# A change to a kernel

A Trainium2 kernel in raw Bass for eight cores. Each change is traced through the code before it is run; then its result is given, and at the end why.

## The inputs

The reference program's inputs, by name, type and shape, before any split over the cores:

~~~text
x: float32 [2, 1024, 256]
cond_1024: float32 [2, 256]
L0_cond_W: float32 [512, 512]
L0_cond_W_b: float32 [512]
L0_cond_U: float32 [512, 256]
L0_cond_U_b: float32 [256]
L0_attn_Wq: float32 [1024, 128]
L0_attn_Wk: float32 [256, 128]
L0_attn_Wv: float32 [256, 128]
L0_attn_Wo: float32 [256, 1024]
L0_attn_q_phase_angle: float32 [16]
L0_attn_alibi_log_slopes: float32 [16]
L0_cond2_W1: float32 [256, 256]
L0_cond2_b1: float32 [256]
L0_cond2_W2: float32 [256, 256]
L0_cond2_b2: float32 [256]
L0_ffn_Wg: float32 [8, 256]
L0_ffn_bg: float32 [8]
L0_ffn_W1: float32 [8, 64, 256]
L0_ffn_W2: float32 [8, 256, 64]
~~~

## The kernel

This version passes the check below. Parts that the changes do not touch are left out, as marked.

~~~python
from contextlib import ExitStack
import concourse.bass as bass
import numpy as np
from concourse import mybir
F32 = mybir.dt.float32
F16 = mybir.dt.float16
U32 = mybir.dt.uint32
I32 = mybir.dt.int32
ACT = mybir.ActivationFunctionType
ALU = mybir.AluOpType
AX = mybir.AxisListType
P = 128
B, T, D = 2, 1024, 256
CORES = 8
STRIPES = CORES // B
ROWS = T // STRIPES
KT = D // P
G3 = 3 * D
GT = G3 // P
WSCALE = 64.0
STEPS = 16
CHUNKS = T // STEPS
QUAD = 4
# ... lines 24 to 29 left out
HEADS, GROUPS, HD = 16, 4, 64
REP = HEADS // GROUPS
INNER = HEADS * HD
IC = INNER // P
NB = T // P
KEY_CHUNKS = P // STEPS
# ... lines 36 to 46 left out
EXPERTS, RANK = 8, 64
ER = EXPERTS * RANK
MT = ER // P
QB = ROWS // P
FFN_SCALE = 2.0
TOK, POS = 0, 1
# ... lines 53 to 57 left out
def build(nc, ins, out):
    with ExitStack() as ctx:
        def sb(name, shape, dt=F32):
            return ctx.enter_context(nc.sbuf_tensor(name, shape, dt))
        kept = Kept()
        kept.ident = sb("ident", [P, P])
        kept.ident16, kept.ident_less = sb("ident16", [P, P], F16), sb("ident_less", [P, P], F16)
        kept.big_ident, kept.ident_by_key = sb("big_ident", [P, P], F16), sb("ident_by_key", [P, P], F16)
        kept.hist_hi, kept.hist_lo = (sb(name, [P, KT, NB, STEPS, KEY_CHUNKS], F16) for name in ("hist_hi", "hist_lo"))
        kept.stripe_is = sb("stripe_is", [P, STRIPES])
        kept.x_rows = sb("x_rows", [P, KT, ROWS])
        kept.wq_hi, kept.wq_lo = sb("wq_hi", [P, INNER], F16), sb("wq_lo", [P, INNER], F16)
        kept.wkv_hi, kept.wkv_lo = sb("wkv_hi", [P, 2, GROUPS * HD], F16), sb("wkv_lo", [P, 2, GROUPS * HD], F16)
        kept.woT_hi, kept.woT_lo = sb("woT_hi", [P, IC, D], F16), sb("woT_lo", [P, IC, D], F16)
        kept.w1_hi, kept.w1_lo = sb("w1_hi", [P, KT, ER], F16), sb("w1_lo", [P, KT, ER], F16)
        kept.wg_hi, kept.wg_lo = sb("wg_hi", [P, KT, EXPERTS], F16), sb("wg_lo", [P, KT, EXPERTS], F16)
        kept.w2T_hi, kept.w2T_lo = sb("w2T_hi", [P, MT, D], F16), sb("w2T_lo", [P, MT, D], F16)
        kept.bg_wide = sb("bg_wide", [P, EXPERTS])
        kept.gate = sb("gate", [P, KT])
        kept.spread = sb("spread", [64, ER], F16)
        kept.expert_no = sb("expert_no", [P, EXPERTS])
        kept.mask_q = sb("mask_q", [P, P], F16)
        kept.mask_k = sb("mask_k", [P, QW], F16)
        kept.wo_raw, kept.w1_raw, kept.w2_raw = sb("wo_raw", [P, IC, D]), sb("w1_raw", [P, KT, ER]), sb("w2_raw", [P, MT, D])
        kept.wg_raw = sb("wg_raw", [P, KT, EXPERTS])
        kept.select = sb("select", [P, STRIPES, P], F16)
        kept.q_a = sb("q_a", [P, GROUPS, NB, REP, QW], F16)
        kept.k_a = sb("k_a", [P, GROUPS, T], F16)
        kept.v_hi, kept.v_lo = sb("v_hi", [P, NB, GROUPS, 2 * HD], F16), sb("v_lo", [P, NB, GROUPS, 2 * HD], F16)
# ... lines 87 to 93 left out
        def _(sp):
            recurrence.sync(sp)
            sp.sem_inc(loaded, 1)
# ... lines 97 to 117 left out
def gru_phase(nc, ctx, sems, ins, kept):
    def sb(name, shape, dt=F32):
        return ctx.enter_context(nc.sbuf_tensor(name, shape, dt))
    def sem(name):
        return sems.enter_context(nc.semaphore(name))
    w_hi, w_lo = sb("w_hi", [P, 2 * KT, G3], F16), sb("w_lo", [P, 2 * KT, G3], F16)
    bias = sb("bias", [P, GT])
    scaled_bias = sb("scaled_bias", [P, GT])
# ... lines 126 to 152 left out
    table_out = sb("table_out", [P, 1])
    beginning = ExitStack()
    def early_sb(name, shape, dt=F32):
        return beginning.enter_context(nc.sbuf_tensor(name, shape, dt))
# ... lines 157 to 185 left out
    banks = [ctx.enter_context(nc.psum_tensor(f"gru_bank{i}", [P, 512], F32)) for i in range(8)]
    r_bank, u_bank, c_bank, cand_bank, side_bank = banks[0:2], banks[2:4], banks[4:6], banks[6], banks[7]
# ... lines 188 to 218 left out
    off_set, off_r_set, off_rh_set, off_u_set, off_z_set, off_c_set, off_kept, off_seen = (sem(name) for name in (
        "off_set", "off_r_set", "off_rh_set", "off_u_set", "off_z_set", "off_c_set", "off_kept", "off_seen"))
    verdict = {name: sem(f"verdict_{name}") for name in ("pe", "act", "dve", "pool")}
    W_PARTS = (slice(0, 2 * D), slice(2 * D, G3))
# ... lines 223 to 227 left out
    W_PIECES = [(KT * n + k, slice(D * g, D * (g + 1))) for n in range(2) for g in range(G3 // D) for k in range(KT)]
# ... lines 229 to 237 left out
    early = [(wkv_raw[:, n, :], kept.wkv_hi[:, n, :]) for n in range(2)]
    for n in range(2):
        half, cols = slice(HEADS // 2 * n, HEADS // 2 * (n + 1)), slice(512 * n, 512 * (n + 1))
        early += [(wq_turned[:, half, :, :].rearrange("p h d x -> p (h d x)"), kept.wq_hi[:, cols])]
# ... lines 242 to 246 left out
    def in_blocks(state):
        return state.rearrange("p k (b j) -> p k b j", j=KEY_CHUNKS)
# ... lines 249 to 267 left out
    def uh_number(number, s):
        return with_state(number, s) - number
    off_bank = [cand_bank, side_bank]
    layer_bank, back_bank = r_bank[1], [cand_bank, side_bank, cand_bank, u_bank[1]]
    def off_at(n):
        return off_bank[n % 2][:, :].rearrange("p (s k j) -> p s k j", s=4, k=KT)[:, n // 2 % 4, :, :]
    def quad(a, n):
        return a[:, :, QUAD * n:QUAD * (n + 1), :]
    def four_sums(bank, n):
        return bank[n % 2][:, :].rearrange("p (k q j) -> p k q j", k=KT, q=QUAD)
# ... lines 278 to 288 stand in the diff
                    one_pass()
# ... lines 290 to 295 stand in the diff
        sp.dma_start(angle[:, :], ins["angle"].broadcast_to((P, HEADS))).then_inc(angle_in, 16)
        for c in range(2):
            sp.dma_start(xT[:, :, HALF_T * c:HALF_T * (c + 1)],
                         ins["xT"].rearrange("(k p) t -> p k t", p=P)[:, :, HALF_T * c:HALF_T * (c + 1)]).then_inc(x_in[c], 16)
        sp.dma_start(kept.ident16[:, :], ins["ident16"]).then_inc(ident16_in, 16)
        for c in range(2):
            sp.wait_ge(x_in[c], 16)
        for name, at, part_in in zip(("W", "U"), W_PARTS, w_in[1]):
            sp.dma_start(w_raw[:, KT:2 * KT, at], ins[name][KT * P:2 * KT * P, :].rearrange("(k p) n -> p k n", p=P)).then_inc(part_in, 16)
        sp.dma_start(kept.ident[:, :], ins["ident"]).then_inc(ident_in, 16)
# ... lines 306 to 308 left out
        sp.dma_start(kept.stripe_is[:, :], ins["stripe_is"].broadcast_to((P, STRIPES))).then_inc(stripe_in, 16)
# ... lines 310 to 332 left out
    def run_pool(pool):
# ... lines 334 to 348 left out
        G.tensor_scalar(scaled_bias[:, :], bias[:, :], WSCALE, None, ALU.mult).then_inc(bias_set, 1)
        step(G.memset(ones[:, :], 1.0))
        def x_high(c):
            pool.wait_ge(x_in[c], 16)
            at = slice(HALF_CHUNKS * c, HALF_CHUNKS * (c + 1))
# ... lines 354 to 360 left out
        def rotation(n):
            half = slice(HEADS // 2 * n, HEADS // 2 * (n + 1))
            raw, cos_w, sin_w = wq_raw[:, half, :, :], by_head(cos[:, half], HD // 2), by_head(sin[:, half], HD // 2)
            for x, first, second, op in ((0, cos_w, sin_w, ALU.subtract), (1, sin_w, cos_w, ALU.add)):
                beside_step(6 * n + 3 * x)
                step(G.tensor_tensor(even[:, :, :], raw[:, :, :, 0], first, ALU.mult))
# ... lines 367 to 370 left out
            pool.sem_inc(rotated, 1)
        def beside_step(i):
            pool.wait_ge(fine_uh_set, min(3 + i, uh_number(PASSES - 1, 0)))
        def position_rows(j):
            g, first = divmod(2 * j, REP)
            step(G.tensor_copy(kept.q_a[64:96, g, :, first:first + 2, :],
                               slope_rest[64:96, 2 * j:2 * j + 2].rearrange("p (a h b) -> p a h b", a=1, b=1).broadcast_to((32, NB, 2, QW))))
# ... lines 378 to 393 left out
        for n in range(3):
            step(G.tensor_scalar(part[:, n, :], part[:, n, :], kept.ident[64:67, 64 + n:65 + n], None, ALU.mult))
# ... lines 396 to 404 left out
        def history():
            for q in range(STEPS):
                pool.wait_ge(hist_hi_set, q + 1)
                G.tensor_tensor(kept.hist_lo[:, :, :, q, :], in_blocks(h32[q % 2][:, :, :]), kept.hist_hi[:, :, :, q, :], ALU.subtract).then_inc(hist_lo_set, 1)
            pool.sem_inc(hist_hi_set, -STEPS)
        def weight_low(i):
# ... lines 411 to 413 left out
            else:
                pool.wait_ge(part_hi_set, i // 2 + 2)
                heads, cols = slice(4 * (i - 2), 4 * (i - 1)), slice(256 * (i - 2), 256 * (i - 1))
# ... lines 417 to 431 left out
        def sizes():
# ... lines 433 to 435 left out
            for q in range(STEPS - 1):
                pool.wait_ge(off_kept, q + 1)
                step(G.tensor_tensor(in_blocks(off_sq[:, :, :]), kept.hist_lo[:, :, :, q, :], kept.hist_lo[:, :, :, q, :], ALU.mult))
                step(G.tensor_tensor(miss_sq[:, 1, :, :], miss_sq[:, 1, :, :], off_sq[:, :, :], ALU.add))
            pool.sem_inc(off_seen, 1)
# ... lines 441 to 443 left out
    def run_act(act):
        A = nc.scalar.activation
# ... lines 446 to 455 left out
        def rough(n):
            h, m = units[n]
            act.wait_ge(xp_sums, n + 1)
            A(unit_steps(xp_hi[:, m, :, :], h), unit_sums(banks[ROUGH_BANK[n]]), ACT.Identity, bias=scaled_bias[:, m:m + 1]).then_inc(xp_hi_act, 1)
        def full(i):
            h, m = units[i]
            act.wait_ge(xp_sums, len(units) + i + 1)
            A(unit_steps(xp_lo[:, m, :, :], h), unit_sums(off_bank[i % 2]), ACT.Identity, bias=scaled_bias[:, m:m + 1]).then_inc(xp_split, 1)
# ... lines 464 to 467 left out
        A(slope[64:67, :], slope[64:67, :], ACT.Exp).then_inc(slope_exp_set, 1)
# ... lines 469 to 480 left out
        def by_key(to, of):
            blocks = of.shape[1] // P
# ... lines 483 to 514 left out
        def keep(q):
            act.wait_ge(h32_set, q + 1)
            A(kept.hist_hi[:, :, :, q, :], in_blocks(h32[q % 2][:, :, :]), ACT.Copy).then_inc(hist_hi_set, 1)
        def fine_pass(number, beside=None):
# ... lines 519 to 531 left out
            for s in range(FINE):
# ... lines 533 to 554 left out
                elif fill(full_units(number, s), 1) and beside is not None and s:
                    next(beside, None)
            if precise:
                keep_path(FINE - 1)
                fill(len(units), 2)
                act.sem_inc(r_sum, -with_state(number, last))
                for counted_up in (u_sum, c_sum_set):
                    act.sem_inc(counted_up, -fine_number(number, last))
        def scale_up(m):
            act.wait_ge(rest_set, m + 1)
            first = QUAD * m + 1
            A(rest_up[:, :, first:first + QUAD, :], quad(rest, m), ACT.Copy, scale=UP).then_inc(rest_up_set, 1)
# ... lines 567 to 589 left out
        def linear_pass(number, beside):
            before = (STEPS + 1) * number
            for l in range(STEPS + 1):
# ... lines 593 to 595 left out
                if number and l:
                    A(kept.hist_lo[:, :, :, l - 1, :], in_blocks(off_at(l)), ACT.Copy, scale=1 / UP).then_inc(off_kept, 1)
                if number == 0 and l == QUAD:
                    scale_up(QUADS - 1)
                elif l < STEPS:
                    next(beside, None)
        def one_pass():
# ... lines 603 to 613 left out
            for counted_up in (r_sum, u_sum, c_sum_set):
                act.sem_inc(counted_up, -STEPS)
        act.wait_ge(ident16_in, 16)
        A(kept.ident_less[:, :], kept.ident16[:, :], ACT.Copy, scale=-1.0).then_inc(ident_less_set, 1)
        work = preparation()
        full_done = 0
        for number in range(PASSES):
            fine_pass(number, work if number < PASSES - 1 else None)
        evaluate()
        linear_pass(0, work)
# ... lines 624 to 630 stand in the diff
            k, at = W_PIECES[i]
            if k < KT:
                dve.wait_ge(w_hi_set, 2 * KT)
            else:
                dve.wait_ge(u_hi_set, 2 * KT)
            V.scalar_tensor_tensor(out=w_lo[:, k, at], in0=w_raw[:, k, at], scalar=WSCALE, in1=w_hi[:, k, at],
                                   op0=ALU.mult, op1=ALU.subtract).then_inc(w_split, 1)
        def x_by_step(c, k):
            return xT[:, k, HALF_T * c:HALF_T * (c + 1)].rearrange("p (j l) -> p l j", l=STEPS)
# ... lines 640 to 643 left out
        def x_low(c, k):
            dve.wait_ge(x_hi_set[c], k + 1)
            at = slice(HALF_CHUNKS * c, HALF_CHUNKS * (c + 1))
            V.tensor_tensor(xT_lo[:, k, :, at], x_by_step(c, k), xT_hi[:, k, :, at], ALU.subtract).then_inc(x_split, 1)
        def rough(n):
            h, m = units[n]
            dve.wait_ge(xp_sums, n + 1)
            V.tensor_scalar(unit_steps(xp_hi[:, m, :, :], h), unit_sums(banks[ROUGH_BANK[n]]), scaled_bias[:, m:m + 1], None, ALU.add).then_inc(xp_hi_dve, 1)
        V.memset(zeros[:, :], 0.0)
        V.memset(kept.v_hi[:, :, :, HD:2 * HD], 1.0).then_inc(warm_set, 1)
        V.memset(kept.v_lo[:, :, :, HD:2 * HD], 0.0)
# ... lines 655 to 754 left out
        def third_pass():
# ... lines 756 to 790 left out
            for counted_up in (r_set, u_set):
                dve.sem_inc(counted_up, -with_state(PASSES - 1, last))
            dve.sem_inc(c_set, -fine_number(PASSES - 1, last))
# ... lines 794 to 869 left out
        def compare_off():
            ratio = (SMALL / (AGREE * UP)) ** 2
            dve.wait_ge(off_kept, STEPS)
            V.tensor_tensor(miss[:, :, 0:CHUNKS - 1], off_at(STEPS)[:, :, 0:CHUNKS - 1], ahead_of[:, :, 0:CHUNKS - 1], ALU.subtract).then_inc(compared, 1)
            dve.wait_ge(compared, 1)
            dve.wait_ge(off_seen, 1)
# ... lines 876 to 881 left out
            dve.sem_inc(compared, -3)
# ... lines 883 to 916 left out
        def compare():
# ... lines 918 to 924 left out
            dve.sem_inc(compared, -3)
        def conclude():
            dve.wait_ge(verdict["dve"], 1)
            dve.sem_inc(verdict["dve"], -1)
            V.tensor_copy(unsettled[:, :], side_bank[0:1, 0:1]).then_inc(verdict["dve"], 1)
            dve.wait_ge(verdict["dve"], 1)
            for name in ("pe", "act", "pool"):
                dve.sem_inc(verdict[name], 1)
        def last_pass():
# ... lines 934 to 936 left out
            for counted_up in (hist_lo_set, r_set, u_set, c_set, h32_set, uh32_set, t32_set, rh32_set):
                dve.sem_inc(counted_up, -STEPS)
            conclude()
        def again():
# ... lines 941 to 944 left out
            dve.sem_inc(compared, -2)
            V.tensor_tensor(t_lo[:, :, :], start[:, :, :], t_hi[:, :, :], ALU.subtract).then_inc(t_lo_set, 1)
            dve.sem_inc(t_hi_set, 1)
# ... lines 948 to 965 left out
    def run_pe(pe):
        MM = nc.tensor.matmul
        def keep_warm(count, bank=banks[0]):
            for _ in range(count):
                MM(bank[0:HD, 0:GROUPS * HD], kept.v_hi[:, 0, 0, HD:2 * HD], kept.v_hi[:, 0, :, HD:2 * HD], start=True, stop=True)
# ... lines 971 to 976 left out
        def full_unit_parts():
            for i, (h, m) in enumerate(units):
                cols, bank = slice(P * m, P * (m + 1)), unit_sums(off_bank[i % 2])
# ... lines 980 to 1011 left out
        def products(bank, l, g, of, weights, fresh=False):
# ... lines 1013 to 1098 left out
        def one_pass():
# ... lines 1100 to 1123 left out
            for counted_up in (t_hi_set, t_lo_set, rh_hi_set, rh_lo_set):
                pe.sem_inc(counted_up, -STEPS)
            for counted_up in (uh_hi_set, uh_lo_set):
                pe.sem_inc(counted_up, 1 - STEPS)
# ... lines 1128 to 1133 left out
        def four_products(bank, n, g, of, weights):
            for w in weights:
                for k in range(KT):
                    for m in range(KT):
                        mm = MM(four_sums(bank, n)[:, m, :, :], w[:, KT + k, g * D + m * P:g * D + (m + 1) * P], of[:, k, :, :],
                                start=False, stop=True, skip_group_check=True)
            return mm
        def back(n):
            for k in range(KT):
                for ident, first in ((kept.ident16, QUAD * n), (kept.ident_less, QUAD * n + 1)):
                    mm = MM(four_back(n)[:, k, :, :], ident[:, :], path[:, k, first:first + QUAD, :], start=(k == 0 and ident is kept.ident16), stop=True, skip_group_check=True)
            return mm
        def evaluate():
# ... lines 1147 to 1149 left out
            for n in range(QUADS + 1):
# ... lines 1151 to 1176 left out
                elif n < QUADS - 1:
                    pe.wait_ge(xp_split, len(units))
                    back(n).then_inc(back_sum, 1)
        def rest_products(n):
            skip = int(n == 0)
            for k in range(KT):
                for m in range(KT):
                    yield MM(four_sums(r_bank, n)[:, m, skip:, :], w_hi[:, KT + k, R * D + m * P:R * D + (m + 1) * P],
                             rest_up[:, k, QUAD * n + skip:QUAD * (n + 1), :], start=(m == k == 0), stop=True, skip_group_check=True)
        def add_off(n, part):
            return MM(off_at(n), kept.ident16[:, :], part, start=False, stop=True, skip_group_check=True)
        def linear_pass(number):
# ... lines 1189 to 1192 left out
            keep_warm(10, r_bank[1])
# ... lines 1194 to 1197 left out
            MM(off_at(0), kept.ident16[:, :], start, start=True, stop=True, skip_group_check=True).then_inc(off_sum, 1)
            products(r_bank, 0, R, start, (w_hi,)).then_inc(off_r_sum, 1)
            for l in range(STEPS):
# ... lines 1201 to 1216 left out
                if number and l:
                    pe.wait_ge(off_kept, l)
                MM(off_at(n), kept.ident16[:, :], rest_up[:, :, n, :], start=(n // 2 % 4 == 0), stop=True, skip_group_check=True)
# ... lines 1220 to 1229 left out
        def layer(w, rhs):
            for m in range(KT):
                for k in range(KT):
                    mm = MM(layer_bank[:, m:m + 1], w[:, k, P * m:P * (m + 1)], rhs[:, k:k + 1],
                            start=(m == 0 and k == 0), stop=True, skip_group_check=True)
            mm.then_inc(layer_sums, 1)
        def check():
            pe.wait_ge(counted, 1)
            pe.sem_inc(counted, -1)
            MM(side_bank[0:1, 0:1], apart[:, :], ones[:, :], start=True, stop=True).then_inc(verdict["dve"], 1)
        def last_pass():
            one_pass()
            check()
        for number in range(PASSES):
            fine_pass(number)
        take(full_parts, FULL_PARTS * len(units))
# ... lines 1246 to 1255 stand in the diff
        return ctx.enter_context(nc.sbuf_tensor(name, shape, dt))
    def sem(name):
        return sems.enter_context(nc.semaphore(f"att_{name}"))
    ident, ident16, big_ident, ident_by_key = kept.ident, kept.ident16, kept.big_ident, kept.ident_by_key
    q_a, k_a, v_hi, v_lo = kept.q_a, kept.k_a, kept.v_hi, kept.v_lo
    q_b, k_b = sb("q_b", [P, GROUPS, NB, REP, QW], F16), sb("k_b", [P, GROUPS, T], F16)
    hist_hi, hist_lo = kept.hist_hi, kept.hist_lo
    mine_hi, mine_lo = sb("mine_hi", [P, ROWS], F16), sb("mine_lo", [P, ROWS], F16)
    peak = sb("peak", [P, 2, GROUPS, NB])
    peak_late = sb("peak_late", [P, GROUPS, NB // 2])
    peak16 = sb("peak16", [P, GROUPS, NB], F16)
# ... lines 1267 to 1269 left out
    table_out = sb("att_table_out", [P, 1])
    prob_sums = [sb(f"prob_sums{i}", [P, 2, P]) for i in range(2)]
    share = [sb(f"share{i}", [P, 2, P]) for i in range(2)]
    att = sb("att", [P, IC, ROWS])
    att_hi, att_lo = sb("att_hi", [P, IC, ROWS], F16), sb("att_lo", [P, IC, ROWS], F16)
    x1T, fT = sb("x1T", [P, KT, ROWS]), sb("fT", [P, KT, ROWS])
    f_hi, f_lo = sb("f_hi", [P, KT, ROWS], F16), sb("f_lo", [P, KT, ROWS], F16)
# ... lines 1277 to 1279 left out
    first, second, either, lead, weight = (sb(name, [P, QB, EXPERTS]) for name in ("first", "second", "either", "lead", "weight"))
    LOW_ROW = 32
    weight_split16 = sb("weight_split16", [P, QB, 64], F16)
    weightT = sb("weightT", [64, ROWS], F16)
    hidden, mixed = sb("hidden", [P, QB, MT, P]), sb("mixed", [P, QB, MT, P])
    mixed_hi, mixed_lo = sb("mixed_hi", [P, QB, MT, P], F16), sb("mixed_lo", [P, QB, MT, P], F16)
    outT = sb("outT_sb", [P, KT, ROWS])
    banks = [ctx.enter_context(nc.psum_tensor(f"att_bank{i}", [P, 512], F32)) for i in range(8)]
    s_bank, m_bank, o_bank = banks[0:2], banks[2:4], [banks[4:6], banks[6:8]]
    y_bank, out_bank, h_bank, w_bank, l_bank, turn_bank = m_bank, m_bank, s_bank, o_bank[1], o_bank[0][0], o_bank[0][1]
    mine_bank = m_bank[1]
    def by_tile(bank, tiles):
        return bank[:, 0:P * tiles].rearrange("p (m q) -> p m q", m=tiles)
    mine_sums, mine_set = sem("mine_sums"), sem("mine_set")
    late_split = sem("late_split")
    LATE_PARTS = 1 + IC + 2 * KT + MT
    side_sums, side_hi, side_lo, side_copied = sem("side_sums"), sem("side_hi"), sem("side_lo"), sem("side_copied")
# ... lines 1297 to 1300 left out
    att_set, att_hi_set, att_split, last_split = sem("att_set"), sem("att_hi_set"), sem("att_split"), sem("last_split")
# ... lines 1302 to 1307 left out
    HALF_NB = NB // 2
    tiles = [(g, half, kb) for g in range(GROUPS) for half in range(2) for kb in range(HALF_NB * (half + 1))]
    PER_GROUP = len(tiles) // GROUPS
    sides = [("k", 0, 0), ("q", 0, 0), ("k", 0, 1), ("v", 0, 0), ("v", 1, 0), ("q", 1, 0), ("v", 2, 0), ("v", 3, 0),
             ("k", 1, 0), ("k", 1, 1), ("q", 2, 0), ("q", 3, 0)]
    AHEAD = 4
    SIDE_AT = {0: 4, 2: 5, 4: 6, 5: 7, 7: 8, 8: 9, 10: 10, PER_GROUP + 8: 11}
    SIDE_AT_TILE = {j: t for t, j in SIDE_AT.items()}
    SIDE_BANK = [4, 5, 6, 7, 5, 6, 7, 6, 7, 6, 7, 4]
    PARTS = {"k": 2, "q": 2, "v": 1}
    parts_before = [sum(PARTS[kind] for kind, _, _ in sides[:j]) for j in range(len(sides) + 1)]
    copies_before = [sum(kind != "v" for kind, _, _ in sides[:j]) for j in range(len(sides) + 1)]
    def bank_before(j):
        return max((i for i in range(j) if SIDE_BANK[i] == SIDE_BANK[j]), default=None)
    def needs(g, half):
        return max([sides.index(("k", g // 2, c)) for c in range(half + 1)] + [sides.index(("q", g, 0))])
    maxima = [(g, qb, c) for g in range(GROUPS) for qb in range(NB) for c in range(qb // HALF_NB + 1)]
    PER_MAX = 3 * HALF_NB
    max_before = [PER_MAX * g + n for g in range(GROUPS) for n in (0, HALF_NB)] + [len(maxima)]
    beside = [[] for _ in tiles]
    before_tiles = [("max", i) for i in range(HALF_NB)] + [("row", 0)]
    for n, count in enumerate((3, 3, 2, 0, 1, 1, 2, 1, 1, 1, 1, 1, 1, 2) + (1,) * PER_GROUP * (GROUPS - 2)):
        done = HALF_NB + sum(op == "max" for ops in beside for op, _ in ops)
        beside[n] += [("max", i) for i in range(done, done + count)]
    beside[3] += [("row", 1)]
    for g in range(1, GROUPS):
        beside[PER_GROUP * (g - 1) + (9 if g == 1 else 8)].append(("row", 2 * g))
        beside[PER_GROUP * g + 2].append(("row", 2 * g + 1))
    turns = before_tiles + [op for ops in beside for op in ops]
    HALF_USED = [HALF_NB, PER_GROUP]
    def max_width(i):
        _, qb, c = maxima[i]
        return min(HALF_T, P * (qb + 1 - HALF_NB * c))
    def first_block(t):
        _, half, kb = tiles[t]
        return max(0, kb - HALF_NB * half)
    def tile_view(buffer, t):
        return buffer[:, 0:P * (HALF_NB - first_block(t))]
    def head_view(bank):
        return bank.rearrange("p (b h i) -> p h b i", b=HALF_NB, h=REP)
# ... lines 1348 to 1355 left out
    def run_pool(pool):
        G = nc.gpsimd
        def outputs_low(g, half):
            at = slice(P * half, P * (half + 1))
# ... lines 1360 to 1362 left out
        def low_parts():
            parts = [(kept.wg_raw, kept.wg_hi, kept.wg_lo, slice(0, KT), slice(0, EXPERTS))]
            parts += [(kept.wo_raw, kept.woT_hi, kept.woT_lo, slice(c, c + 1), slice(0, D)) for c in range(IC)]
# ... lines 1366 to 1384 left out
    def run_act(act):
        A = nc.scalar.activation
        A(table_out[:, :], ident[:, 0:1], ACT.Exp)
        def side_high(j):
            kind, n, c = sides[j]
            bank = banks[SIDE_BANK[j]]
            act.wait_ge(side_sums, j + 1)
# ... lines 1392 to 1394 left out
            else:
                for e in range(2):
                    rows = bank[HD * e:HD * (e + 1), :]
                    if kind == "k":
                        A(k_a[0:HD, 2 * n + e, HALF_T * c:HALF_T * (c + 1)], rows, ACT.Copy, scale=1 / WSCALE).then_inc(side_hi, 1)
# ... lines 1400 to 1407 left out
        def pack(g, half):
            act.wait_ge(probs_used, PER_GROUP * g + HALF_USED[half])
            if g:
                act.wait_ge(share_set, 2 * (2 * (g - 1) + half + 1))
            for b in range(2):
                A(prob_sums[half][HD * b:HD * (b + 1), :, :].rearrange("p e (c i) -> p e c i", i=QW),
                  head_view(o_bank[g % 2][half][HD:P, :])[:, 2 * b:2 * b + 2, :, :], ACT.Copy).then_inc(sums_packed, 1)
        def outputs_high(g, half):
            at = slice(P * half, P * (half + 1))
            act.wait_ge(att_set, 4 * (2 * g + half + 1))
# ... lines 1418 to 1421 left out
        for t in range(len(tiles)):
# ... lines 1423 to 1428 left out
            A(tile_view(probs_hi[r], t), tile, ACT.Exp, scale=SCORE_SCALE).then_inc(probs_set, 1)
# ... lines 1430 to 1456 left out
        A(weightT[0:LOW_ROW + EXPERTS, :], turn_bank[0:LOW_ROW + EXPERTS, 0:ROWS], ACT.Copy).then_inc(weightT_set, 1)
# ... lines 1458 to 1460 left out
    def run_dve(dve):
        V = nc.vector
        V.memset(weight_split16[:, :, :], 0.0)
        dve.wait_ge(mine_sums, 1)
        for h, mine in enumerate((mine_hi, mine_lo)):
            V.tensor_copy(mine[:, :], mine_bank[:, ROWS * h:ROWS * (h + 1)]).then_inc(mine_set, 1)
        def side_low(j):
            kind, n, c = sides[j]
            bank = banks[SIDE_BANK[j]]
            at = slice(HALF_T * c, HALF_T * (c + 1))
            for e in range(PARTS[kind]):
                dve.wait_ge(side_hi, parts_before[j] + e + 1)
# ... lines 1473 to 1480 left out
                V.scalar_tensor_tensor(out=to, in0=of, scalar=1 / WSCALE, in1=high, op0=ALU.mult, op1=ALU.subtract).then_inc(side_lo, 1)
            if kind == "k":
                V.tensor_copy(k_b[HD:P, 2 * n:2 * n + 2, at], k_a[0:HD, 2 * n:2 * n + 2, at]).then_inc(side_copied, 1)
            elif kind == "q":
                V.tensor_copy(q_b[0:HD, n, :, :, :], q_a[0:HD, n, :, :, :]).then_inc(side_copied, 1)
# ... lines 1486 to 1489 left out
        def peaks(i):
            g, half = divmod(i, 2)
            blocks = slice(HALF_NB * half, HALF_NB * (half + 1))
            dve.wait_ge(peak_done, max_before[i + 1])
            if half:
                V.tensor_tensor(peak_late[:, g, :], peak[:, 0, g, blocks], peak[:, 1, g, blocks], ALU.max).then_inc(peak_joined, 1)
                dve.wait_ge(peak_joined, g + 1)
            V.tensor_scalar(peak16[:, g, blocks], peak_late[:, g, :] if half else peak[:, 0, g, blocks], -1 / PEAK_SCALE, None, ALU.mult
# ... lines 1498 to 1504 left out
        def normalize(g, half, steps=range(4)):
            no, at = 2 * g + half, slice(P * half, P * (half + 1))
            for step in steps:
# ... lines 1508 to 1514 left out
                for b in range(2):
                    V.tensor_tensor(block_view(att[HD * e:HD * (e + 1), 2 * g + b, at]), head_view(o_bank[g % 2][half][0:HD, :])[:, 2 * b + e, :, :],
                                    block_view(share[half][HD * b:HD * (b + 1), e, :]), ALU.mult).then_inc(att_set, 1)
        side_low(0)
        take(before_tiles)
        for j in range(1, AHEAD):
            side_low(j)
        for t in range(len(tiles)):
            g, n = t // PER_GROUP, t % PER_GROUP
# ... lines 1524 to 1530 left out
        def outputs_low(half):
            c, at = 2 * GROUPS - 2, slice(P * half, P * (half + 1))
            dve.wait_ge(att_hi_set, c + half + 1)
            V.tensor_tensor(att_lo[:, c:c + 2, at], att[:, c:c + 2, at], att_hi[:, c:c + 2, at], ALU.subtract).then_inc(last_split, 1)
        def residual(q):
            at = slice(P * q, P * (q + 1))
# ... lines 1537 to 1542 left out
        def gated_low(q):
            at = slice(P * q, P * (q + 1))
# ... lines 1545 to 1547 left out
        normalize(GROUPS - 1, 1)
# ... lines 1549 to 1569 left out
        for q in range(QB):
            for n, to in enumerate((first, second)):
# ... lines 1572 to 1574 left out
        V.tensor_tensor(lead[:, :, :], first[:, :, :], second[:, :, :], ALU.subtract).then_inc(router, 1)
        V.tensor_tensor(either[:, :, :], first[:, :, :], second[:, :, :], ALU.add).then_inc(router, 1)
# ... lines 1577 to 1585 left out
                        ).then_inc(weight_split, 1)
        for q in range(QB):
            dve.wait_ge(h_set, q + 1)
            dve.wait_ge(weight_sums, q + 1)
            V.tensor_tensor(mixed[:, q, :, :], by_tile(w_bank[q], MT), hidden[:, q, :, :], ALU.mult).then_inc(mixed_set, 1)
        for q in range(QB):
            dve.wait_ge(mixed_hi_set, q + 1)
            V.tensor_tensor(mixed_lo[:, q, :, :], mixed[:, q, :, :], mixed_hi[:, q, :, :], ALU.subtract).then_inc(mixed_split, 1)
        for q in range(QB):
            at = slice(P * q, P * (q + 1))
# ... lines 1596 to 1628 stand in the diff
                pe.wait_ge(*((peak_done, i + 1) if kind == "max" else (row_set, i + 1)))
            return m_bank[turn_no % 2]
        def maximum(i):
            g, qb, c = maxima[i]
            if i % PER_MAX in (0, HALF_NB):
                pe.wait_ge(side_hi, parts_before[needs(g, qb // HALF_NB) + 1])
            dst, width = bank_of(turns.index(("max", i))), max_width(i)
            masked = c == qb // HALF_NB
            mm = MM(dst[:, 0:width], q_a[0:67, g, qb, :, :].rearrange("p h i -> p (h i)"), k_a[0:67, g, HALF_T * c:HALF_T * c + width],
                    start=True, stop=True, skip_group_check=True)
            if masked:
                mm = MM(dst[:, width - P:width], big_ident[:, :], kept.mask_q[:, :], start=False, stop=True, skip_group_check=True)
            mm.then_inc(peak_sums, 1)
        def row(i):
# ... lines 1643 to 1645 left out
            for b in range(HALF_NB):
                qb = HALF_NB * half + b
                mm = MM(dst[0:1, P * b:P * (b + 1)], peak16[:, g, qb:qb + 1], ident16[:, :],
                        start=b == 0, stop=True, skip_group_check=True)
            mm.then_inc(row_turned, 1)
        def score(t):
# ... lines 1652 to 1659 left out
            keys, queries = slice(P * kb, P * (kb + 1)), slice(HALF_NB * half + first_block(t), HALF_NB * (half + 1))
            masked = kb >= HALF_NB * half
            MM(dst, k_a[0:97, g, keys], q_a[0:97, g, queries, :, :].rearrange("p b h i -> p (b h i)"), start=True, stop=False)
            mm = MM(dst, k_b[:, g, keys], q_b[:, g, queries, :, :].rearrange("p b h i -> p (b h i)"), start=False, stop=True)
            if masked:
                mm = MM(dst[:, 0:P], ident_by_key[:, :], kept.mask_k[:, :].rearrange("p (a q) -> p a q", a=1).broadcast_to((P, REP, QW)),
                        start=False, stop=True, skip_group_check=True)
            mm.then_inc(scores, 1)
        def use(t):
            g, half, kb = tiles[t]
            r = t % RING
            if t % PER_GROUP == 0 and g >= 2:
                pe.wait_ge(att_set, 8 * (g - 1))
            if g == 0 and kb % 2 == 0:
                pe.wait_ge(side_lo, parts_before[sides.index(("v", max(kb // 2, half), 0)) + 1])
            if kb == 0 and g:
                pe.wait_ge(side_lo, parts_before[max(j for j, i in enumerate(SIDE_BANK) if i == 4 + 2 * (g % 2) + half and SIDE_AT_TILE.get(j, 0) <= t) + 1])
            pe.wait_ge(probs_split, t + 1)
            dst = o_bank[g % 2][half][:, P * first_block(t):]
            for i, (p, v) in enumerate(((probs_hi, v_hi), (probs_hi, v_lo), (probs_lo, v_hi))):
                mm = MM(dst, v[:, kb, g, :], tile_view(p[r], t), start=(kb == 0 and i == 0), stop=True, skip_group_check=True)
            mm.then_inc(probs_used, 1)
        def outputs(g, q):
            at = slice(P * q, P * (q + 1))
            pe.wait_ge(*((att_split, 2 * g + q + 1) if g < GROUPS - 1 else (last_split, q + 1)))
            for m in range(KT):
                for c in (2 * g, 2 * g + 1):
                    for i, (w, a) in enumerate(((kept.woT_hi, att_hi), (kept.woT_lo, att_hi), (kept.woT_hi, att_lo))):
                        mm = MM(by_tile(y_bank[q], KT)[:, m, :], w[:, c, P * m:P * (m + 1)], a[:, c, at],
                                start=(g == 0 and m == 0 and c == 0 and i == 0), stop=True, skip_group_check=True)
            if g == GROUPS - 1:
                mm.then_inc(y_sums, 1)
        def mixture(q):
            at = slice(P * q, P * (q + 1))
            pe.wait_ge(f_split, q + 1)
            for k in range(KT):
                for n, (f, w) in enumerate(((f_hi, kept.wg_hi), (f_hi, kept.wg_lo), (f_lo, kept.wg_hi))):
                    mm = MM(l_bank[:, EXPERTS * q:EXPERTS * (q + 1)], f[:, k, at], w[:, k, :], start=(q == 0 and k == 0 and n == 0), stop=True,
                            skip_group_check=True)
            if q == QB - 1:
                mm.then_inc(logit_sums, 1)
            for m in range(MT):
                for k in range(KT):
                    for n, (w, f) in enumerate(((kept.w1_hi, f_hi), (kept.w1_lo, f_hi), (kept.w1_hi, f_lo))):
                        mm = MM(by_tile(h_bank[q], MT)[:, m, :], w[:, k, P * m:P * (m + 1)], f[:, k, at],
                                start=(m == 0 and k == 0 and n == 0), stop=True, skip_group_check=True)
            mm.then_inc(h_sums, 1)
        def take(ops):
            for op, i in ops:
                (maximum if op == "max" else row)(i)
# ... lines 1710 to 1722 stand in the diff
        take(before_tiles[-1:])
        keep_warm(8)
        side(AHEAD)
        for t in range(len(tiles)):
            g, n = t // PER_GROUP, t % PER_GROUP
            score(t)
            take(beside[t])
            if SIDE_AT.get(t, AHEAD) > AHEAD:
                side(SIDE_AT[t])
# ... lines 1732 to 1736 left out
        for g in range(GROUPS):
            outputs(g, 0)
        for g in range(GROUPS):
# ... lines 1740 to 1742 left out
        keep_warm(12, y_bank[1])
        pe.wait_ge(weight_split, 1)
        for q in range(QB):
            mm = MM(turn_bank[0:LOW_ROW + EXPERTS, P * q:P * (q + 1)], weight_split16[:, q, 0:LOW_ROW + EXPERTS], ident16[:, :],
                    start=q == 0, stop=True, skip_group_check=True)
        mm.then_inc(weight_turned, 1)
        keep_warm(4, y_bank[1])
        pe.wait_ge(weightT_set, 1)
        for q in range(QB):
            for m in range(MT):
                mm = MM(by_tile(w_bank[q], MT)[:, m, :], kept.spread[0:LOW_ROW + EXPERTS, P * m:P * (m + 1)],
                        weightT[0:LOW_ROW + EXPERTS, P * q:P * (q + 1)], start=m == 0, stop=True, skip_group_check=True)
            mm.then_inc(weight_sums, 1)
        for q in range(QB):
            if q == 0:
                keep_warm(11, y_bank[1])
            products = ((kept.w2T_hi, mixed_hi), (kept.w2T_lo, mixed_hi), (kept.w2T_hi, mixed_lo))
            pe.wait_ge(mixed_hi_set, q + 1)
            for i, (w, mix) in enumerate(products):
                if mix is mixed_lo:
                    pe.wait_ge(mixed_split, q + 1)
                for k in range(KT):
                    for m in range(MT):
                        mm = MM(by_tile(out_bank[q], KT)[:, k, :], w[:, m, P * k:P * (k + 1)], mix[:, q, m, :],
                                start=(i == 0 and k == 0 and m == 0), stop=True, skip_group_check=True)
            mm.then_inc(out_sums, 1)
    return Programs(run_sync, run_pool, run_act, run_dve, run_pe)
_INS = {"xT": (D, T), "xT_rows": (D, ROWS), "cond": (P, KT), "W": (2 * D, 2 * D), "U": (2 * D, D), "gru_bias": (P, GT),
        "angle": (1, HEADS), "log_slope": (1, HEADS), "wqT": (P, INNER), "wkT": (P, GROUPS * HD),
        "wvT": (P, GROUPS * HD), "woT": (INNER, D), "c1T": (D, D), "c2T": (D, D), "c_bias": (P, 2 * KT), "wgT": (D, EXPERTS),
        "bg": (1, EXPERTS), "w1T": (D, ER), "w2T": (ER, D),
        "ident": (P, P), "expert_no": (1, EXPERTS), "stripe_is": (1, STRIPES)}
_INS16 = {"ident16": (P, P), "big_ident": (P, P), "key_rows": (P - HD, T), "mask_q": (P, P), "mask_k": (P, QW), "spread": (64, ER)}
def build_program(nc):
    ins = {name: nc.dram_tensor(f"in_{name}", shape, F32, kind="ExternalInput").ap() for name, shape in _INS.items()}
    ins |= {name: nc.dram_tensor(f"in_{name}", shape, F16, kind="ExternalInput").ap() for name, shape in _INS16.items()}
    out = nc.dram_tensor("outT", (D, ROWS), F32, kind="ExternalOutput").ap()
    build(nc, ins, out)
def constants():
    key_rows = np.zeros((P - HD, T), np.float16)
# ... lines 1783 to 1787 left out
    return {"ident": np.eye(P, dtype=np.float32), "ident16": np.eye(P, dtype=np.float16),
            "big_ident": (MASK_STEP * np.eye(P)).astype(np.float16), "key_rows": key_rows, "spread": spread,
            "expert_no": np.arange(EXPERTS, dtype=np.float32).reshape(1, EXPERTS)}
def stripe_constants(s):
    queries, keys = STRIPES * np.arange(QW) + s, np.arange(P)
    mask = np.where(keys[None, :] > queries[:, None], MASKED, 0.0).astype(np.float16)
    return {"mask_q": np.tile(mask, (REP, 1)), "mask_k": np.ascontiguousarray(mask.T),
            "stripe_is": (np.arange(STRIPES) == s).astype(np.float32).reshape(1, STRIPES)}
def kernel(**inputs):
# ... lines 1797 to 1813 left out
    for core in range(CORES):
        b, s = divmod(core, STRIPES)
        maps.append({**shared, "xT": lay(a["x"][b].T), "xT_rows": lay(a["x"][b, s::STRIPES].T),
# ... lines 1817 to 1819 left out
    for core in range(CORES):
        b, s = divmod(core, STRIPES)
        full[b, s::STRIPES] = result.results[core]["outT"].T
    return full
~~~

## The check

Each version is built for the chip and then run in the instruction-level simulator with its race detector on. The run must end, and the outputs must be finite and agree with the reference within bounds. A version can fail by a data race, a semaphore race, a deadlock, NaN or inf, wrong values, a read of memory that it has not written, or a refusal by the build. The simulator fills memory that was never written with NaN and refuses most reads of bytes that still belong to an earlier tile. The race detector takes semaphore waits and drains, with what follows from them, as order. Queue order serves between TensorE's matmuls and transposes, except in the row-tile case below; on another engine it does not order a compute instruction's write after an earlier compute instruction's read, whatever the distance. It also counts as data races, when nothing orders them, two engines on one PSUM bank and 32-partition quadrant, reads included; two matmuls from different row tiles of one tiling mode into one bank and quadrant; and two Pool instructions in which different Q7 cores both read or both write the same 16 partitions, the cores being counted from each operand's start partition. A wait on an engine's compute instruction covers its earlier compute instructions. Most reads of SBUF or PSUM bytes last written under another tensor's name are refused, padding included.

## Change 1, to the kernel above

~~~diff
--- before.py
+++ after.py
@@ -278,11 +278,13 @@
     def four_back(n):
         return back_bank[n][:, :].rearrange("p (k q j) -> p k q j", k=KT, q=QUAD)
     QUADS = STEPS // QUAD
-    def until_settled(engine, name, one_pass):
+    def until_settled(engine, name, one_pass, first=None, then=None):
         engine.wait_ge(verdict[name], 1)
         engine.sem_inc(verdict[name], -1)
         more = engine.value_load(unsettled[0:1, 0:1], min_val=0, max_val=P)
         with engine.If(more > 0):
+            if first is not None:
+                first(engine)
             with engine.Fori(0, 2 * CHUNKS):
                 again = engine.value_load(unsettled[0:1, 0:1], min_val=0, max_val=P)
                 with engine.If(again > 0):
@@ -290,6 +292,8 @@
                     engine.wait_ge(verdict[name], 1)
                     engine.sem_inc(verdict[name], -1)
                 engine.nop()
+            if then is not None:
+                then(engine)
             engine.nop()
     TABLES, REST, COND, LATE, KEYS = 16 * 2, 16 * 7, 16 * 2, 16 * 5, 16 * 3
     def run_sync(sp):
@@ -624,7 +628,10 @@
         linear_pass(1, work)
         for _ in work:
             pass
-        until_settled(act, "act", one_pass)
+        def exponentials(act):
+            A(table_out[:, :], kept.ident[:, 0:1], ACT.Exp)
+        exponentials(act)
+        until_settled(act, "act", one_pass, None, exponentials)
     def run_dve(dve):
         V = nc.vector
         def weight_low(i):
@@ -1246,10 +1253,11 @@
         evaluate()
         linear_pass(0)
         linear_pass(1)
-        keep_warm(8)
+        pe.wait_ge(off_kept, STEPS)
+        pe.wait_ge(off_seen, 1)
+        kept.first_products(pe)
         check()
-        keep_warm(8)
-        until_settled(pe, "pe", last_pass)
+        until_settled(pe, "pe", last_pass, kept.forget_products, kept.first_products)
     return Programs(run_sync, run_pool, run_act, run_dve, run_pe)
 def attention_phase(nc, ctx, sems, out, kept):
     def sb(name, shape, dt=F32):
@@ -1596,33 +1604,48 @@
             dve.wait_ge(out_sums, q + 1)
             V.scalar_tensor_tensor(out=outT[:, :, at], in0=by_tile(out_bank[q], KT), scalar=1 / WSCALE, in1=x1T[:, :, at],
                                    op0=ALU.mult, op1=ALU.add).then_inc(out_set, 1)
+    def side_products(pe, j):
+        MM = nc.tensor.matmul
+        kind, n, c = sides[j]
+        bank = banks[SIDE_BANK[j]]
+        blocks = slice(HALF_NB * c, HALF_NB * (c + 1))
+        if j >= AHEAD:
+            pe.wait_ge(side_lo, parts_before[bank_before(j) + 1])
+            if SIDE_AT_TILE[j] >= PER_GROUP:
+                pe.wait_ge(att_set, 8)
+        if kind == "k":
+            cols = slice(P * n, P * (n + 1))
+            for i, (w, h) in enumerate(((kept.wkv_hi, hist_hi), (kept.wkv_lo, hist_hi), (kept.wkv_hi, hist_lo))):
+                mm = MM(bank[:, :], w[:, 0, cols], h[:, POS, blocks, :, :].rearrange("p b l j -> p (b l j)"), start=i == 0, stop=i == 2)
+        elif kind == "q":
+            pe.wait_ge(mine_set, 2)
+            for pair in range(2):
+                cols = slice(REP * HD * n + P * pair, REP * HD * n + P * (pair + 1))
+                for i, (w, h) in enumerate(((kept.wq_hi, mine_hi), (kept.wq_lo, mine_hi), (kept.wq_hi, mine_lo))):
+                    mm = MM(bank[:, :].rearrange("p (b a i) -> p a b i", a=2, b=NB)[:, pair, :, :], w[:, cols], h[:, :], start=(pair == 0 and i == 0), stop=True,
+                            skip_group_check=True)
+        else:
+            for a in range(2):
+                for i, (h, w) in enumerate(((hist_hi, kept.wkv_hi), (hist_hi, kept.wkv_lo), (hist_lo, kept.wkv_hi))):
+                    mm = MM(bank[:, GROUPS * HD * a:GROUPS * HD * (a + 1)], h[:, TOK, 2 * n + a, :, :].rearrange("p l j -> p (l j)"), w[:, 1, :], start=(a == 0 and i == 0), stop=True,
+                            skip_group_check=True)
+        mm.then_inc(side_sums, 1)
+    def first_products(pe):
+        for h, hist in enumerate((hist_hi, hist_lo)):
+            for s in range(STRIPES):
+                mm = nc.tensor.matmul(mine_bank[:, ROWS * h:ROWS * (h + 1)].rearrange("p (b j a) -> p b a j", b=NB, j=KEY_CHUNKS), kept.select[:, s, :],
+                                      hist[:, POS, :, s::STRIPES, :], start=(h == 0 and s == 0), stop=True,
+                                      skip_group_check=True)
+        mm.then_inc(mine_sums, 1)
+        side_products(pe, 0)
+    def forget_products(pe):
+        pe.sem_inc(mine_sums, -1)
+        pe.sem_inc(side_sums, -1)
+    kept.first_products, kept.forget_products = first_products, forget_products
     def run_pe(pe):
         MM, turn = nc.tensor.matmul, nc.tensor.transpose
         def side(j):
-            kind, n, c = sides[j]
-            bank = banks[SIDE_BANK[j]]
-            blocks = slice(HALF_NB * c, HALF_NB * (c + 1))
-            if j >= AHEAD:
-                pe.wait_ge(side_lo, parts_before[bank_before(j) + 1])
-                if SIDE_AT_TILE[j] >= PER_GROUP:
-                    pe.wait_ge(att_set, 8)
-            if kind == "k":
-                cols = slice(P * n, P * (n + 1))
-                for i, (w, h) in enumerate(((kept.wkv_hi, hist_hi), (kept.wkv_lo, hist_hi), (kept.wkv_hi, hist_lo))):
-                    mm = MM(bank[:, :], w[:, 0, cols], h[:, POS, blocks, :, :].rearrange("p b l j -> p (b l j)"), start=i == 0, stop=i == 2)
-            elif kind == "q":
-                pe.wait_ge(mine_set, 2)
-                for pair in range(2):
-                    cols = slice(REP * HD * n + P * pair, REP * HD * n + P * (pair + 1))
-                    for i, (w, h) in enumerate(((kept.wq_hi, mine_hi), (kept.wq_lo, mine_hi), (kept.wq_hi, mine_lo))):
-                        mm = MM(bank[:, :].rearrange("p (b a i) -> p a b i", a=2, b=NB)[:, pair, :, :], w[:, cols], h[:, :], start=(pair == 0 and i == 0), stop=True,
-                                skip_group_check=True)
-            else:
-                for a in range(2):
-                    for i, (h, w) in enumerate(((hist_hi, kept.wkv_hi), (hist_hi, kept.wkv_lo), (hist_lo, kept.wkv_hi))):
-                        mm = MM(bank[:, GROUPS * HD * a:GROUPS * HD * (a + 1)], h[:, TOK, 2 * n + a, :, :].rearrange("p l j -> p (l j)"), w[:, 1, :], start=(a == 0 and i == 0), stop=True,
-                                skip_group_check=True)
-            mm.then_inc(side_sums, 1)
+            side_products(pe, j)
         def bank_of(turn_no):
             if turn_no >= 2:
                 kind, i = turns[turn_no - 2]
@@ -1710,13 +1733,7 @@
         def keep_warm(count, bank=s_bank[1]):
             for _ in range(count):
                 MM(bank[0:HD, 0:GROUPS * HD], v_hi[:, 0, 0, HD:2 * HD], v_hi[:, 0, :, HD:2 * HD], start=True, stop=True)
-        for h, hist in enumerate((hist_hi, hist_lo)):
-            for s in range(STRIPES):
-                mm = MM(mine_bank[:, ROWS * h:ROWS * (h + 1)].rearrange("p (b j a) -> p b a j", b=NB, j=KEY_CHUNKS), kept.select[:, s, :],
-                        hist[:, POS, :, s::STRIPES, :], start=(h == 0 and s == 0), stop=True,
-                        skip_group_check=True)
-        mm.then_inc(mine_sums, 1)
-        for j in range(AHEAD):
+        for j in range(1, AHEAD):
             side(j)
         take(before_tiles[:-1])
         keep_warm(8)
~~~

### Trace

1. The diff, hunk by hunk.
 - `until_settled` gains `first` and `then`. They run inside `If(more > 0)`, before and after the `Fori`.
 - `run_act` adds `exponentials`: an Exp of `kept.ident[:, 0:1]` into the GRU's `table_out`, issued before `until_settled` and again as `then`.
 - GRU `run_pe` drops two `keep_warm(8)` into bank 0. It waits `off_kept >= 16` and `off_seen >= 1`, calls `kept.first_products(pe)`, then `check()`, and passes `forget_products`/`first_products` to `until_settled`.
 - Attention lifts the body of `side` into `side_products`. `first_products` holds the `mine_bank` matmuls plus side 0, and `forget_products` takes 1 off `mine_sums` and `side_sums`.
 - Attention `run_pe` drops the mine block and starts its loop at `range(1, AHEAD)`.

2. Increments. Before: `mine_sums` 1 from the mine block, `side_sums` 1 per side for j = 0..3, later sides after that. After: `first_products` gives `mine_sums` 1 and `side_sums` 1 (j=0). The loop then gives j = 1, 2, 3, so the count is 4 as before. The waits `dve.wait_ge(mine_sums, 1)` and `act.wait_ge(side_sums, j + 1)` keep their values. Side 0 is `("k", 0, 0)`, so neither the `mine_set` wait nor the `j >= AHEAD` wait is reached: PE cannot wait in the GRU phase on an engine still in that phase. Side 1 is `("q", 0, 0)` and waits `mine_set` 2, which DVE supplies at the start of attention.

3. Can the two new waits be met? `off_kept` is incremented in ACT's `linear_pass` under `if number and l`, so pass 1 gives l = 1..16, which is 16 in all. `off_seen` gets 1 from `pool.sem_inc(off_seen, 1)` after `sizes` has waited `off_kept` up to 15. ACT's last increment needs PE's last sums, which PE issues inside `linear_pass(1)`, before the new waits. Pool needs nothing PE issues later. No cycle appears. No printed line takes either semaphore down; DVE's `compare_off` waits the same two values. Lines 876 to 881 are left out.

4. Which banks are now written early? `mine_bank = m_bank[1]` is att bank 3, and `SIDE_BANK[0]` is att bank 4. Each phase takes eight full banks of 2 KiB, which is all of PSUM, so the att names cover the same physical banks as the GRU names. In allocation order bank 3 is `u_bank[1]` and bank 4 is `c_bank[0]`. Could an engine still be reading those? `u_bank[1]` also serves `back_bank[3]`, which PE writes in `evaluate` and DVE reads in `linear_pass(0)`, before the last linear pass. In the linear pass, r uses `r_bank` by step, and the u and c sums feed the state that `off_at(l + 1)` adds. ACT reads `off_at(16)` only after step 15's chain through u and c, and that read makes `off_kept` 16. So the `off_kept` wait puts those reads before PE's write. The inner linear lines are left out, but the dependence of state 16 on step 15 is what the pass computes.

5. Who touches PSUM beside `first_products`? DVE's `compare_off` reads `off_at(STEPS)`: n=16, `off_bank[0]` = `cand_bank`, bank 6. `check` writes `side_bank`, bank 7, and `conclude` copies from bank 7. `layer_bank` is bank 1. None is bank 3 or 4, so these pairs cannot collide even though they overlap in time. The Trainium skill's PSUM page calls for guarding by bank × quadrant; different banks satisfy it.

6. Operands. `hist_lo[..., l - 1, :]` is written by ACT for l = 1..16, each with `off_kept`; count 16 covers every slot. On the settled path `hist_hi` is written by Pool's `history_from_path`, before `sizes`, so `off_seen` covers it. Pool's `history` writes to `hist_lo` come only on the repeat path, after these reads. `sizes` only reads `hist_lo`, and Pool's and PE's reads of this SBUF tensor do not conflict. `wkv_hi`/`wkv_lo` are prepared early; Pool's low parts precede `sizes`, and `part_hi_set` is waited by Pool before its low part, so `off_seen` carries both. The writer of `kept.select` is left out. If it is Pool before `sizes`, or ACT before its last `off_kept`, the two waits cover it; ACT's tail `for _ in work: pass` is the only printed place that might come later, and nothing printed puts `select` there.

7. Names and bits. All SBUF operands are `kept` tensors living through both phases, so no stale name is read. On bank 3 the first matmul has `start` (h=0, s=0), which clears the whole bank. The following s add onto set columns, and the h=1 columns are overwritten by their first matmul because their bits are clear. On bank 4 `start=i == 0` opens one 512-column group. The GRU wrote those banks last, and only attention reads them under att names, after these writes.

8. Does anything before attention destroy banks 3 and 4? In the settled case PE issues `check` (bank 7) and no other GRU matmul; the removed `keep_warm` went to bank 0. Attention's own `keep_warm(8)` calls use `s_bank[1]`, bank 1. Sides 1..3 use banks 5, 6, 7. DVE reads bank 7 in `conclude` before it sends PE its verdict, and PE waits that verdict before side 3. The products survive.

9. The unsettled path. PE waits `verdict["pe"]`, which DVE sends only after its copy of the `check` matmul's result. That matmul follows `first_products`, and matmuls complete in program order, so both counts are 1 before `forget_products` takes them to 0. DVE and ACT reach their attention waits only after a further verdict, which needs PE's next `check`, after the decrement. Thus no wait can be met by the forgotten count. The next `keep(q)` and `history` overwrite hist only after ACT's and Pool's verdicts, hence after PE's first reads.

10. After the loop `first_products` runs again and needs the new hist. DVE's `last_pass` takes `hist_lo_set` down by 16 before `conclude`, and each `hist_lo` step waits `hist_hi_set`. PE's last verdict follows `conclude`, so reads come after writes. Reuse of banks 3 and 4 comes after ACT's pass has consumed the u and c sums. Counts return to 1 and 1.

11. `exponentials` on ACT: `table_out` is [P, 1] F32 and `kept.ident[:, 0:1]` is [P, 1]; both are legal SBUF operands. `ident` is loaded by DMA with `ident_in`. Does ACT have order after it? Pool reads `kept.ident[64:67, ...]` in its position work, before it raises `rotated`, and ACT waits `rotated` before its linear pass. Pool's wait on `ident_in` is in left-out lines, but Pool's read requires one. `table_out` is in the GRU's `ctx`, not `beginning`, so nothing early aliases it; earlier ACT use is separated by many waits on other engines' answers to ACT.

12. Definition order: `kept.first_products` must exist when GRU `run_pe` is traced. `recurrence.sync(sp)` is called inside a block function, and `attention_phase` sets the attribute when it returns its programs. The lines placing that call before the blocks are left out; nothing printed contradicts it.

13. Weighing. Counts, banks, decrement order and hist order all close. The riskiest new access is the early write of banks 3 and 4 beside the end of the GRU phase, closed by `pe.wait_ge(off_kept, STEPS)`. The main residue is the unseen writer of `select`, for which `pe.wait_ge(off_seen, 1)` appears to serve. The forecast is a pass, with a data race as the likeliest alternative.

Verdict before the run: it passes the check (chance of passing: 75 in 100).

### Result

The version passed the check. It also gave the right result on a Trainium2 chip.

## Why change 1 passed

A near version produced NaN or inf:

~~~text
NonfiniteError: dt.float32@scaled_bias_set:[[6, 128], [1, 1]]_acted has 7 nonfinite elements, 5.46875%
~~~

From that version to this one:

~~~diff
--- before.py
+++ after.py
@@ -630,5 +630,5 @@
             pass
         def exponentials(act):
-            A(table_out[:, :], scaled_bias[:, 0:1], ACT.Exp)
+            A(table_out[:, :], kept.ident[:, 0:1], ACT.Exp)
         exponentials(act)
         until_settled(act, "act", one_pass, None, exponentials)
~~~

The near version exponentiates `scaled_bias[:, 0:1]`, which is `WSCALE` = 64 times the GRU bias. Exp passes the fp32 limit for arguments above about 88.7, so a bias above about 1.39 in column 0 gives inf. The message names a tensor whose name contains `scaled_bias_set`, with 7 nonfinite elements; 5.46875% of 128 is 7, one [P, 1] column. The pattern `[[6, 128], [1, 1]]` is one column of the [P, 6] `scaled_bias`, the operand of the new activation, and that activation is the only line that differs. The passing version differs only in the operand: `kept.ident[:, 0:1]` comes from `np.eye`, so the column holds 0 and 1 and Exp gives 1 and about 2.72. The result of this activation is used only to have the Exp table in place; the near version failed on it all the same.

The other place that could break is the early write of attention banks 3 and 4 while the GRU phase ends. `pe.wait_ge(off_kept, STEPS)` puts those matmuls after ACT's last `off_at` copy, and `pe.wait_ge(off_seen, 1)` after Pool's history work. On the repeat path `pe.sem_inc(mine_sums, -1)` and `pe.sem_inc(side_sums, -1)` restore the counts before the second products. That the repeat path ran is not shown.

The trace in hindsight. The forecast was right. Steps 2 and 4 carry it for the settled path: counts, and the wait before banks 3 and 4 are rewritten. Step 9, the decrements before any attention wait, bears only on the repeat path, which is not shown to have run. Step 11 tested the operand's legality and arrival but not its values, which is the point where the near version failed; the column of `np.eye` closes it. Steps 4, 6, 11 and 12 rested partly on left-out lines: the inner linear pass, the writer of `kept.select`, the order after `ident_in`, and where `attention_phase` is called. The pass settles these for the simulated run's path, not for an unsettled run unless that path was taken.

To carry over. When an activation is added only to bring a table in, check the range of its operand as well as its readiness: Exp of a column scaled by 64 can overflow although nothing uses the result.
